# A change to a kernel

A Trainium2 kernel in Tile for eight cores. Each change is traced through the code before it is run; then its result is given, and at the end why.

## The inputs

From the reference program:

~~~python
kernel_name = 'mk_sandwich_d1_jaxref_r8_2447eb'
~~~

The reference program's inputs, by name, type and shape, before any split over the cores:

~~~text
L0_attn_x: bfloat16 [4, 512, 256]
L0_attn_w_qkv: bfloat16 [768, 256]
L0_attn_b_qkv: bfloat16 [768]
L0_attn_w_out: bfloat16 [256, 256]
L0_attn_b_out: bfloat16 [256]
L0_ffn_W1: bfloat16 [1024, 256]
L0_ffn_W2: bfloat16 [256, 1024]
L0_ffn_W3: bfloat16 [1024, 256]
~~~

## The kernel

This version passes the check below.

~~~python
from contextlib import ExitStack
import numpy as np
import ml_dtypes
import concourse.bass as bass
import concourse.tile as tile
from concourse import mybir
from concourse.replica_groups import (
    PhysicalAddress,
    get_dma_mask_from_physical,
    logical_to_physical_core_id,
)
BF = mybir.dt.bfloat16
F32 = mybir.dt.float32
ACT = mybir.ActivationFunctionType
ALU = mybir.AluOpType
NP_BF = ml_dtypes.bfloat16
EPS = 1e-5
def input_shard_spec():
    return {
        "L0_attn_x": (("core_a", "core_b"), None, None),
        "L0_ffn_W1": (("core_a", "core_b", "hbm"), None),
        "L0_ffn_W2": (("core_a", "core_b", "hbm"), None),
        "L0_ffn_W3": (("core_a", "core_b", "hbm"), None),
    }
C_ID, C_R, C_H, C_ONE, C_I32 = 0, 128, 256, 384, 448
N_CA = 448 + 8 * 256
B_MASK, B_SEL, B_CS = 0, 128, 192
N_CB = 192 + 1024
def _had(n):
    had = np.array([[1.0]])
    while had.shape[0] < n:
        had = np.block([[had, had], [had, -had]])
    return had
def _const_a():
    a = np.zeros((128, N_CA), np.float32)
    a[:, C_ID:C_ID + 128] = np.eye(128)
    for i in range(64):
        a[2 * i + 1, C_R + 2 * i] = -1.0
        a[2 * i, C_R + 2 * i + 1] = 1.0
    a[:, C_H:C_H + 128] = _had(128) / 32.0
    a[:, C_ONE:C_ONE + 16] = 1.0
    a[:, C_ONE + 48:C_ONE + 64] = 1.0
    h8 = _had(8)
    for s in range(8):
        for o in range(8):
            a[:32, C_I32 + s * 256 + o * 32:C_I32 + s * 256 + (o + 1) * 32] = h8[o, s] * np.eye(32)
    return a.astype(NP_BF)
def _rope(pos):
    freqs = 10000.0 ** (-np.arange(8, dtype=np.float64) / 8)
    th = freqs[(np.arange(128) % 16) // 2][:, None] * pos[None, :]
    return np.cos(th), np.sin(th)
def _const_cs():
    c, s = _rope(np.arange(512.0))
    return np.concatenate([c, s], axis=1).astype(NP_BF)
def _const_b():
    out = np.zeros((2, 128, N_CB), np.float32)
    for p in range(2):
        c, s_ = _rope(2.0 * np.arange(256) + p)
        odd = (np.arange(128) // 16) % 2
        for T in range(2):
            for v in range(2):
                for s, tab in enumerate((c, s_)):
                    o = B_CS + T * 512 + v * 256 + s * 128
                    out[p, :, o:o + 128] = tab[:, T * 128:(T + 1) * 128] * (odd == v)[:, None]
        m = np.arange(128)[:, None] <= 2 * np.arange(64)[None, :] + p
        out[p, :, B_MASK:B_MASK + 64] = m
        out[p, :, B_MASK + 64:B_MASK + 128] = m
        for i in range(64):
            out[p, 2 * i + p, B_SEL + i] = 1.0
    return out.astype(NP_BF)
def kernel(tc, ins, outs):
    nc = tc.nc
    x, wqkv, bqkv = ins["L0_attn_x"], ins["L0_attn_w_qkv"], ins["L0_attn_b_qkv"]
    wout, bout = ins["L0_attn_w_out"], ins["L0_attn_b_out"]
    w1, w2, w3 = ins["L0_ffn_W1"], ins["L0_ffn_W2"], ins["L0_ffn_W3"]
    out = outs[0]
    ca_d = nc.inline_tensor(_const_a(), name="const_a")
    cs_d = nc.inline_tensor(_const_cs(), name="const_cs")
    cb_d = nc.inline_tensor(_const_b(), name="const_b")
    GROUPS = [list(range(8))]
    E = mybir.EngineType
    ALL = {E.PE, E.Activation, E.DVE, E.Pool, E.SP}
    with ExitStack() as st:
        sb = st.enter_context(tc.sbuf_pool(name="sb", bufs=1))
        wk = st.enter_context(tc.sbuf_pool(name="wk", bufs=2))
        ps = st.enter_context(tc.psum_pool(name="ps", bufs=1))
        manual = ExitStack()
        manual.enter_context(tc.manual_schedule(engines=ALL))
        def psS(dt=F32, shape=(128, 2, 512)):
            return ps.tile(list(shape), dt, name="psS", tag="S", bufs=2)
        def psP(dt=F32, shape=(128, 512)):
            return ps.tile(list(shape), dt, name="psP", tag="P", bufs=2)
        def psC(dt=F32, shape=(128, 512)):
            return ps.tile(list(shape), dt, name="psC", tag="C", bufs=2)
        xk = sb.tile([128, 4, 256], BF, name="xk")
        xs = x[0, :, :].rearrange("(t p) d -> p t d", p=128)
        ca = sb.tile([128, C_I32], BF, name="ca")
        ca8 = sb.tile([32, 2048], BF, name="ca8")
        cb = sb.tile([128, N_CB], BF, name="cb")
        cs = sb.tile([128, 2, 512], BF, name="cs")
        brow = sb.tile([128, 512], BF, name="brow")
        bqk = sb.tile([128, 512], BF, name="bqk")
        bcol = sb.tile([128, 2], BF, name="bcol")
        w13 = sb.tile([128, 2, 256], BF, name="w13")
        w2c = sb.tile([32, 1024], BF, name="w2c")
        wo = sb.tile([128, 2, 256], BF, name="wo")
        borow = sb.tile([1, 256], BF, name="borow")
        xr = sb.tile([128, 2, 256], BF, name="xr")
        csv = cs_d[:, :].rearrange("p (s t) -> p s t", s=2)
        wqv = wqkv[:, :].rearrange("(two g f) d -> f g two d", f=128, g=2)
        wq = sb.tile([128, 2, 2, 256], BF, name="wq")
        wv = sb.tile([128, 2, 256], BF, name="wv")
        nc.gpsimd.memset(brow[:], 0.0)
        nc.gpsimd.memset(bqk[:], 0.0)
        nc.sync.dma_start(out=xk[:, 0:2, :], in_=xs[:, 0:2, :])
        nc.scalar.dma_start(out=ca[:, 0:256], in_=ca_d[:, 0:256])
        nc.scalar.dma_start(out=wq[:, 0, :, :], in_=wqv[:, 0, 0:2, :])
        nc.scalar.dma_start(out=wq[:, 1, :, :], in_=wqv[:, 1, 0:2, :])
        nc.scalar.preload_act_table_set("natural_log_exp_and_others")
        pid = nc.sync.partition_id()
        par = pid % 2
        cbp = cb_d[bass.ds(par, 1), :, :].rearrange("o p c -> (o p) c")
        nc.sync.dma_start(out=cb[:, 0:B_CS + 512], in_=cbp[:, 0:B_CS + 512])
        nc.sync.dma_start(out=brow[0:1, :], in_=bqkv[0:512].rearrange("(o f) -> o f", o=1))
        nc.sync.dma_start(out=cs[:, :, 0:256], in_=csv[:, :, 0:256])
        nc.sync.dma_start(out=xk[:, 2:4, :], in_=xs[:, 2:4, :])
        nc.sync.dma_start(out=w13[:, 0, :], in_=w1[:, :])
        nc.sync.dma_start(out=w13[:, 1, :], in_=w3[:, :])
        nc.sync.dma_start(out=w2c[:], in_=w2[:, :])
        nc.sync.dma_start(out=ca8[:], in_=ca_d[0:32, C_I32:])
        nc.sync.dma_start(out=wv[:], in_=wqkv[512:768, :].rearrange("(r f) d -> f r d", f=128))
        nc.sync.dma_start(out=ca[:, 256:C_I32], in_=ca_d[:, 256:C_I32])
        nc.sync.dma_start(out=cs[:, :, 256:512], in_=csv[:, :, 256:512])
        nc.sync.dma_start(out=cb[:, B_CS + 512:], in_=cbp[:, B_CS + 512:])
        nc.sync.dma_start(out=wo[:], in_=wout[:, :].rearrange("(r f) d -> f r d", f=128))
        nc.sync.dma_start(out=borow[:], in_=bout[:].rearrange("(o f) -> o f", o=1))
        with nc.allow_non_contiguous_dma(reason="small bias columns"):
            nc.sync.dma_start(out=bcol[:], in_=bqkv[512:768].rearrange("(r f) -> f r", f=128))
        nc.sync.dma_start(
            out=xr[:],
            in_=x[0, :, :].rearrange("(T q two) d -> q T two d", T=2, q=128, two=2)[:, :, bass.ds(par, 1), :].rearrange("q T o d -> q T (o d)"),
        )
        ident = ca[:, C_ID:C_ID + 128]
        warm = sb.tile([128, 512], BF, name="warm")
        nc.vector.memset(warm[:], 0.0)
        onerow = sb.tile([128, 256], BF, name="onerow")
        nc.vector.memset(onerow[:], 1.0)
        eps_t = sb.tile([128, 1], F32, name="eps_t")
        nc.vector.memset(eps_t[:], EPS)
        vp = sb.tile([128, 4, 16, 32], BF, name="vp")
        nc.gpsimd.memset(vp[:], 0.0)
        mhalf = sb.tile([128, 2], F32, name="mhalf")
        nc.gpsimd.memset(mhalf[:], -0.5)
        def warm_pe(n, p=None):
            p = psP() if p is None else p
            for _ in range(n):
                nc.tensor.matmul(p[:], warm[:, 0:128], warm[:], start=True, stop=True)
        def warm_s(n, cnt):
            for i in range(cnt):
                nc.tensor.matmul(pS[n][:, i % 2, 448:512], warm[:, 0:128], warm[:, 0:64], start=True, stop=True)
        def ln_rstd(mv, n, name):
            rs = wk.tile([128, n], F32, name="rs_" + name)
            nc.gpsimd.tensor_scalar(rs[:], mv[:, :, 1], EPS, None, ALU.add)
            nc.gpsimd.tensor_tensor(rs[:], rs[:], mhalf[:, 0:n], ALU.pow)
            return rs
        def ln_bn(src_list, name):
            n = len(src_list)
            stt = wk.tile([128, n, 6], F32, name="bst_" + name)
            mv = wk.tile([128, n, 2], F32, name="mv_" + name)
            for i, s in enumerate(src_list):
                nc.vector.bn_stats(stt[:, i, :], s)
            for i in range(n):
                nc.vector.bn_aggr(mv[:, i, :], stt[:, i, :])
            return mv
        def ln_rstd_act(mv, n, name):
            lnv = wk.tile([128, n], F32, name="lnv_" + name)
            nc.scalar.activation(lnv[:], mv[:, :, 1], ACT.Ln, bias=eps_t[:])
            rs = wk.tile([128, n], F32, name="rs_" + name)
            nc.scalar.activation(rs[:], lnv[:], ACT.Exp, scale=-0.5)
            return rs
        wT = sb.tile([128, 2, 2, 2, 256], BF, name="wT")
        def prep_wqk_mm(g):
            pw = psS(F32, (128, 2, 2, 256))
            for k in range(2):
                for w in range(2):
                    nc.tensor.matmul(pw[:, k, w, :], wq[:, g, w, k * 128:(k + 1) * 128], ca[:, C_ID:C_ID + 256], start=True, stop=True)
            return pw
        wvT = sb.tile([128, 2, 256], BF, name="wvT")
        def prep_wv():
            p = psC(BF, (128, 2, 256))
            for k in range(2):
                for r in range(2):
                    nc.tensor.transpose(p[:, k, r * 128:(r + 1) * 128], wv[:, r, k * 128:(k + 1) * 128], ident)
            return p
        def prep_bias():
            pr = lambda ap, o: ap.rearrange("p (f two) -> p f two", two=2)[:, :, o]
            nc.gpsimd.tensor_scalar(pr(bqk[0:1, :], 0), pr(brow[0:1, :], 1), -1.0, None, ALU.mult)
            nc.gpsimd.tensor_copy(pr(bqk[0:1, :], 1), pr(brow[0:1, :], 0))
        def brw(s, r):
            return (brow, bqk)[s][:, r * 128:(r + 1) * 128]
        xT = sb.tile([128, 2, 4, 192], BF, name="xT")
        idsel = cb[:, B_SEL:B_SEL + 64]
        def front_xh(T, mv, rs):
            xh = wk.tile([128, 2, 256], BF, name="xh", tag="xh")
            for i in range(2):
                nc.vector.tensor_scalar(xh[:, i, :], xk[:, 2 * T + i, :], mv[:, i, 0:1], rs[:, i:i + 1], ALU.subtract, ALU.mult)
            return xh
        def front_xT_mm(xh, i, p):
            for k in range(2):
                nc.tensor.matmul(p[:, k, 0:128], xh[:, i, k * 128:(k + 1) * 128], ident, start=True, stop=True)
                nc.tensor.matmul(p[:, k, 128:192], xh[:, i, k * 128:(k + 1) * 128], idsel, start=True, stop=True)
            return p
        kT = sb.tile([128, 2, 512], BF, name="kT")
        qT = sb.tile([128, 2, 2, 256], BF, name="qT")
        csO = [cb[:, B_CS + T * 512:B_CS + (T + 1) * 512].rearrange("p (v s t) -> p v s t", v=2, s=2) for T in range(2)]
        def q_mm(T, g, p):
            for s in range(2):
                nc.tensor.matmul(p[:, s, :], brw(s, g), onerow[:, 0:128], start=True, stop=False)
                for k in range(2):
                    nc.tensor.matmul(p[:, s, :], wT[:, g, k, 0, s * 128:(s + 1) * 128], xT[:, k, 2 * T:2 * T + 2, 128:192], start=False, stop=(k == 1))
            return p
        def q_rope1(T, g, p):
            tq = wk.tile([128, 2, 2, 128], BF, name="tq", tag="tq")
            nc.vector.tensor_tensor(tq[:], p[:].unsqueeze(1).to_broadcast([128, 2, 2, 128]), csO[T], ALU.mult)
            return tq
        def q_rope2(T, g, tq, eng):
            eng.tensor_tensor(qT[:, g, :, T * 128:(T + 1) * 128], tq[:, :, 0, :], tq[:, :, 1, :], ALU.add)
        def k_mm(T, g, p):
            for s in range(2):
                nc.tensor.matmul(p[:, s, :], brw(s, 2 + g), onerow[:], start=True, stop=False)
                for k in range(2):
                    nc.tensor.matmul(p[:, s, :], wT[:, g, k, 1, s * 128:(s + 1) * 128], xT[:, k, 2 * T:2 * T + 2, 0:128], start=False, stop=(k == 1))
            return p
        def k_rope1(T, g, p):
            tk = wk.tile([128, 2, 256], BF, name="tk", tag="tk")
            nc.vector.tensor_tensor(tk[:], p[:], cs[:, :, T * 256:(T + 1) * 256], ALU.mult)
            return tk
        def k_rope2(T, g, tk, eng):
            eng.tensor_tensor(kT[:, g, T * 256:(T + 1) * 256], tk[:, 0, :], tk[:, 1, :], ALU.add)
        def v_mm(T, p):
            for i in range(2):
                for k in range(2):
                    nc.tensor.matmul(p[:, i, :], xT[:, k, 2 * T + i, 0:128], wvT[:, k, :], start=(k == 0), stop=(k == 1))
            return p
        def v_copy(T, p):
            for v in range(2):
                nc.scalar.copy(
                    vp[:, 2 * T:2 * T + 2, :, :].rearrange("p t (h v) c -> p t h v c", v=2)[:, :, :, v, 16 * v:16 * v + 16],
                    p[:].rearrange("p t (h v c) -> p t h v c", v=2, c=16)[:, :, :, v, :],
                )
        mask2 = cb[:, B_MASK:B_MASK + 128]
        aT = sb.tile([128, 2, 256], BF, name="aT")
        onesv = [ca[:, C_ONE:C_ONE + 32], ca[:, C_ONE + 32:C_ONE + 64]]
        BLK = (
            ((1, 64, 64, 0), (0, 0, 128, 64)),
            ((0, 128, 128, 0), (1, 128, 128, 128), (3, 192, 64, 256), (2, 128, 128, 320)),
        )
        PVO = ((0, 1), (0, 1, 2, 3))
        def scores(T, g, v, pS, ip, base):
            for kt, q0, n, off in BLK[T]:
                for ii in range(2):
                    i = 2 * ip + ii
                    sl = slice(32 * i, 32 * i + 32)
                    nc.tensor.matmul(pS[:, ii, base + off:base + off + n], kT[sl, g, kt * 128:(kt + 1) * 128], qT[sl, g, v, q0:q0 + n], start=True, stop=True, tile_position=(32 * i, 0))
        def pv(T, g, v, po, pl, ips, pts, base, first, last):
            blks = {b[0]: b for b in BLK[T]}
            for kt in PVO[T]:
                _, q0, n, off = blks[kt]
                qs = slice(q0 - 128 * T, q0 - 128 * T + n)
                for w in range(2):
                    for ip, p in zip(ips, pts):
                        for ii in range(2):
                            i = 2 * ip + ii
                            sl = slice(32 * i, 32 * i + 32)
                            h = g * 8 + 2 * i + v
                            f, l = first and kt == PVO[T][0], last and kt == PVO[T][-1]
                            lhs = (vp[:, kt, h, :], onesv[v])[w]
                            nc.tensor.matmul((po, pl)[w][sl, qs], lhs, p[:, ii, base + off:base + off + n], start=f, stop=l, tile_position=(0, 32 * i))
        def normalize(T, g):
            po, pl = acc[T, g]
            rl = wk.tile([128, 128], F32, name="rl", tag="rl")
            nc.vector.reciprocal(rl[:], pl[:])
            nc.vector.tensor_tensor(aT[:, g, T * 128:(T + 1) * 128], po[:], rl[:], ALU.mult)
        STEPS = [(0, g, None, ip) for g in range(2) for ip in range(2)] + [(1, g, v, ip) for g in range(2) for v in range(2) for ip in range(2)]
        pS, pt, acc = {}, {}, {}
        def s_mm(n):
            T, g, v, ip = STEPS[n]
            pS[n] = psS()
            if T == 0:
                for v in range(2):
                    scores(0, g, v, pS[n], ip, 192 * v)
            else:
                scores(1, g, v, pS[n], ip, 0)
        def s_exp(n):
            T, g, v, ip = STEPS[n]
            w = 384 if T == 0 else 448
            p = pt[n] = wk.tile([128, 2, w], BF, name=f"pt{T}", tag=f"pt{T}", bufs=4)
            nc.scalar.activation(p[:], pS[n][:, :, 0:w], ACT.Exp, scale=0.25)
        def s_mask(n, eng):
            T, g, v, ip = STEPS[n]
            p = pt[n]
            if T == 0:
                m = p[:].rearrange("p i (v c) -> p (i v) c", v=2)[:, :, 0:128]
                eng.tensor_tensor(m, m, mask2.unsqueeze(1).to_broadcast([128, 4, 128]), ALU.mult)
            else:
                eng.tensor_tensor(p[:, :, 256:384], p[:, :, 256:384], mask2.unsqueeze(1).to_broadcast([128, 2, 128]), ALU.mult)
        def s_pv2(n):
            T, g, v, ip = STEPS[n]
            if (T, g) not in acc:
                acc[T, g] = (psP(F32, (128, 128)), psP(F32, (128, 128)))
            po, pl = acc[T, g]
            two = [pt[n - 1], pt[n]]
            if T == 0:
                for v in range(2):
                    pv(0, g, v, po, pl, [0, 1], two, 192 * v, v == 0, v == 1)
            else:
                pv(1, g, v, po, pl, [0, 1], two, 0, v == 0, v == 1)
        mine = sb.tile([128, 768], BF, name="mine")
        every = sb.tile([128, 8, 768], BF, name="every")
        def prep_w13():
            p = psS(BF, (128, 2, 1024))[:, 0, 0:512]
            for k in range(2):
                for w in range(2):
                    c = k * 256 + w * 128
                    nc.tensor.transpose(p[:, c:c + 128], w13[:, w, k * 128:(k + 1) * 128], ident)
            return p
        def prep_w2():
            pu = psS()[:, 0, 0:256]
            for s in range(8):
                nc.tensor.matmul(pu, w2c[:, s * 128:(s + 1) * 128], ca8[:, s * 256:(s + 1) * 256], start=(s == 0), stop=(s == 7))
            return pu
        def prep_w2b(u2):
            pu2 = psC(F32, (128, 256))
            nc.tensor.matmul(pu2[:], ca[:, C_H:C_H + 128], u2[:], start=True, stop=True)
            return pu2
        share = {}
        def share_start():
            share["st"] = ExitStack()
            cc = share["cc"] = share["st"].enter_context(tc.collective(replica_groups=GROUPS, shared_outs=[every[:]], sems=1))
            share["inc"] = cc.remote_dma_broadcast_einops(every[:], mine[:], remote_sem=cc.sems[0], repeat="R p f -> S p R f")
        def share_wait():
            cc = share["cc"]
            cc.wait_inc(cc.sems[0], share["inc"], acquire=[every[:]])
            share["st"].close()
        woT = sb.tile([128, 2, 256], BF, name="woT")
        brow2 = sb.tile([1, 256], BF, name="brow2")
        def prep_wo():
            p = psC(BF, (128, 2, 256))
            for k in range(2):
                for r in range(2):
                    nc.tensor.transpose(p[:, k, r * 128:(r + 1) * 128], wo[:, r, k * 128:(k + 1) * 128], ident)
            nc.vector.tensor_copy(woT[:], p[:])
        def prep_bo():
            pb = psC(F32, (1, 256))
            for k in range(2):
                nc.tensor.matmul(pb[:], bcol[:, k:k + 1], woT[:, k, :], start=(k == 0), stop=(k == 1))
            nc.vector.tensor_tensor(brow2[:], pb[:], borow[:], ALU.add)
        x1 = sb.tile([128, 2, 256], BF, name="x1")
        fin = sb.tile([128, 2, 256], BF, name="fin")
        def chain(T):
            def ln_rstd1(mv, name):
                return ln_rstd(mv, 1, name) if name != "l41" else ln_rstd_act(mv, 1, name)
            py = psC(F32, (128, 256)) if T == 0 else psP(F32, (128, 256))
            nc.tensor.matmul(py[:], onerow[0:1, 0:128], brow2[:], start=True, stop=False)
            for k in range(2):
                nc.tensor.matmul(py[:], aT[:, k, T * 128:(T + 1) * 128], woT[:, k, :], start=False, stop=(k == 1))
            mv = ln_bn([py[:]], f"l2{T}")
            rs = ln_rstd1(mv, f"l2{T}")
            yield
            t1 = wk.tile([128, 256], BF, name="t1", tag="t1")
            nc.vector.tensor_scalar(t1[:], py[:], mv[:, 0, 0:1], rs[:], ALU.subtract, ALU.mult)
            nc.vector.tensor_tensor(x1[:, T, :], t1[:], xr[:, T, :], ALU.add)
            mv = ln_bn([x1[:, T, :]], f"l3{T}")
            rs = ln_rstd1(mv, f"l3{T}")
            yield
            z = wk.tile([128, 256], BF, name="z", tag="z")
            nc.vector.tensor_scalar(z[:], x1[:, T, :], mv[:, 0, 0:1], rs[:], ALU.subtract, ALU.mult)
            pz = psC(BF, (128, 2, 128))
            for k in range(2):
                nc.tensor.transpose(pz[:, k, :], z[:, k * 128:(k + 1) * 128], ident)
            zT = wk.tile([128, 2, 128], BF, name="zT", tag="zT")
            nc.vector.tensor_copy(zT[:], pz[:])
            yield
            hid = wk.tile([128, 8, 128], BF, name="hid", tag="hid")
            for jp in range(4):
                pg = psC(F32, (128, 2, 2, 128)) if T == 0 else psS(F32, (128, 2, 2, 256))[:, :, :, 0:128]
                for w in range(2):
                    for jj in range(2):
                        for k in range(2):
                            c = k * 256 + w * 128
                            nc.tensor.matmul(pg[:, w, jj, :], every[:, 2 * jp + jj, c:c + 128], zT[:, k, :], start=(k == 0), stop=(k == 1))
                hj = hid[:, 2 * jp:2 * jp + 2, :]
                sg = wk.tile([128, 2, 128], BF, name="sg", tag="sg")
                nc.scalar.activation(sg[:], pg[:, 0, :, :], ACT.Silu)
                nc.vector.tensor_tensor(hj, pg[:, 1, :, :], sg[:], ALU.mult)
                yield
            if T == 1:
                nc.scalar.preload_act_table_set("natural_log_exp_and_others")
            pd = psC(F32, (128, 256)) if T == 0 else psP(F32, (128, 256))
            for j in range(8):
                nc.tensor.matmul(pd[:], hid[:, j, :], every[:, :, 512 + j * 32:512 + (j + 1) * 32], start=(j == 0), stop=(j == 7))
            mv = ln_bn([pd[:]], f"l4{T}")
            rs = ln_rstd1(mv, f"l4{T}")
            yield
            t2 = wk.tile([128, 256], BF, name="t2", tag="t2")
            nc.vector.tensor_scalar(t2[:], pd[:], mv[:, 0, 0:1], rs[:], ALU.subtract, ALU.mult)
            nc.vector.tensor_tensor(fin[:, T, :], t2[:], x1[:, T, :], ALU.add)
            yield
        V = nc.vector
        G = nc.gpsimd
        warm_pe(6)
        mv0 = ln_bn([xk[:, 0, :], xk[:, 1, :]], "l10")
        rs0 = ln_rstd_act(mv0, 2, "l10")
        pw0 = prep_wqk_mm(0)
        nc.scalar.copy(wT[:, 0, 0, :, :], pw0[:, 0, :, :])
        nc.scalar.copy(wT[:, 0, 1, :, :], pw0[:, 1, :, :])
        prep_bias()
        xh0 = front_xh(0, mv0, rs0)
        px0 = front_xT_mm(xh0, 0, psP(F32, (128, 2, 192)))
        px1 = front_xT_mm(xh0, 1, psP(F32, (128, 2, 192)))
        V.tensor_copy(xT[:, :, 0, :], px0[:])
        nc.scalar.copy(xT[:, :, 1, :], px1[:])
        pw1 = prep_wqk_mm(1)
        nc.scalar.copy(wT[:, 1, 0, :, :], pw1[:, 0, :, :])
        nc.scalar.copy(wT[:, 1, 1, :, :], pw1[:, 1, :, :])
        nc.scalar.preload_act_table_set("exp_and_others")
        mv1 = ln_bn([xk[:, 2, :], xk[:, 3, :]], "l11")
        rs1 = ln_rstd(mv1, 2, "l11")
        pk = k_mm(0, 0, psP(F32, (128, 2, 256)))
        pq = q_mm(0, 0, psC(F32, (128, 2, 128)))
        pk1 = k_mm(0, 1, psP(F32, (128, 2, 256)))
        pq1 = q_mm(0, 1, psC(F32, (128, 2, 128)))
        tk = k_rope1(0, 0, pk)
        tq = q_rope1(0, 0, pq)
        k_rope2(0, 0, tk, V)
        q_rope2(0, 0, tq, V)
        p13 = prep_w13()
        nc.scalar.copy(mine[:, 0:512], p13)
        pu = prep_w2()
        u2 = wk.tile([128, 256], BF, name="u2", tag="u2", bufs=1)
        nc.scalar.copy(u2[:], pu)
        s_mm(0)
        warm_s(0, 6)
        s_mm(1)
        warm_s(1, 6)
        tk1 = k_rope1(0, 1, pk1)
        tq1 = q_rope1(0, 1, pq1)
        k_rope2(0, 1, tk1, V)
        q_rope2(0, 1, tq1, V)
        pwv = prep_wv()
        s_exp(0)
        nc.scalar.copy(wvT[:], pwv[:])
        pu2 = prep_w2b(u2)
        s_mask(0, V)
        xh1 = front_xh(1, mv1, rs1)
        s_exp(1)
        nc.scalar.copy(mine[:, 512:768], pu2[:])
        share_start()
        s_mm(2)
        pv0 = v_mm(0, psC(F32, (128, 2, 256)))
        v_copy(0, pv0)
        s_mask(1, V)
        px2 = front_xT_mm(xh1, 0, psC(F32, (128, 2, 192)))
        s_exp(2)
        s_mm(3)
        nc.scalar.copy(xT[:, :, 2, :], px2[:])
        px3 = front_xT_mm(xh1, 1, psC(F32, (128, 2, 192)))
        V.tensor_copy(xT[:, :, 3, :], px3[:])
        s_pv2(1)
        s_exp(3)
        pk = k_mm(1, 0, psC(F32, (128, 2, 256)))
        pq = q_mm(1, 0, psC(F32, (128, 2, 128)))
        s_mask(2, V)
        tk = k_rope1(1, 0, pk)
        tq = q_rope1(1, 0, pq)
        k_rope2(1, 0, tk, V)
        q_rope2(1, 0, tq, V)
        s_mm(4)
        s_mask(3, V)
        s_mm(5)
        warm_s(5, 8)
        normalize(0, 0)
        pk1 = k_mm(1, 1, psC(F32, (128, 2, 256)))
        pq1 = q_mm(1, 1, psC(F32, (128, 2, 128)))
        s_pv2(3)
        s_exp(4)
        s_mask(4, G)
        tk1 = k_rope1(1, 1, pk1)
        tq1 = q_rope1(1, 1, pq1)
        pv1 = v_mm(1, psC(F32, (128, 2, 256)))
        v_copy(1, pv1)
        k_rope2(1, 1, tk1, V)
        q_rope2(1, 1, tq1, V)
        s_mm(6)
        s_exp(5)
        s_mask(5, G)
        normalize(0, 1)
        prep_wo()
        s_mm(7)
        s_exp(6)
        s_pv2(5)
        prep_bo()
        s_mm(8)
        c0 = chain(0)
        s_mask(6, V)
        s_exp(7)
        next(c0)
        s_mask(7, V)
        s_mm(9)
        s_pv2(7)
        s_exp(8)
        s_mask(8, V)
        s_mm(10)
        normalize(1, 0)
        s_exp(9)
        s_mask(9, V)
        s_mm(11)
        s_pv2(9)
        next(c0)
        s_exp(10)
        s_mask(10, V)
        s_exp(11)
        nc.scalar.preload_act_table_set("silu_and_others")
        share_wait()
        s_mask(11, V)
        s_pv2(11)
        warm_pe(2, psC())
        next(c0)
        normalize(1, 1)
        warm_pe(2, psC())
        next(c0)
        c1 = chain(1)
        next(c1)
        next(c0)
        next(c0)
        next(c1)
        next(c0)
        next(c0)
        warm_pe(3)
        next(c1)
        next(c1)
        next(c1)
        next(c0)
        for _ in c1:
            pass
        manual.close()
        fin_all = sb.tile([128, 4, 2, 2, 256], BF, name="fin_all")
        with tc.collective(replica_groups=GROUPS, shared_outs=[fin_all[:]], sems=1) as cc:
            for arm in tc.SwitchCoreId([mybir.EngineType.Pool, mybir.EngineType.SP, mybir.EngineType.Activation]):
                rank = arm.logical % 8
                node = arm.pa.node_id
                if rank == 0:
                    total = 0
                    dst = logical_to_physical_core_id(arm.logical, node)
                    for r in range(1, 8):
                        src = logical_to_physical_core_id(arm.logical + r, node)
                        total += 2 * bin(get_dma_mask_from_physical(src, dst)).count("1")
                    cc.wait_entry_barrier(synchronizes=[fin_all[:]])
                    ov = out[:, :, :].rearrange("b (T q two) d -> q (b T) two d", T=2, q=128, two=2)
                    nc.sync.dma_start(out=ov[:, 0:2, 0, :], in_=fin[:])
                    cc.wait_inc(cc.sems[0], total, acquire=[fin_all[:]])
                    fv = fin_all[:].rearrange("q b T p d -> q (b T) p d")
                    nc.scalar.dma_start(out=ov[:, 2:5, :, :], in_=fv[:, 2:5, :, :])
                    nc.sync.dma_start(out=ov[:, 0:2, 1, :], in_=fv[:, 0:2, 1, :])
                    nc.sync.dma_start(out=ov[:, 5:8, :, :], in_=fv[:, 5:8, :, :])
                else:
                    dst = logical_to_physical_core_id(arm.logical - rank, node)
                    pa = PhysicalAddress.from_phys(dst, node_id=node)
                    for T in range(2):
                        cc.remote_dma(
                            fin_all[:, rank // 2, T, rank % 2, :],
                            fin[:, T, :],
                            remote_sem=cc.sems[0],
                            pid=pa.pnc,
                            routing_id=pa.rid,
                            dma_engine_mask=get_dma_mask_from_physical(arm.pa.phys, dst),
                        )
~~~

## The check

Each version is built for the chip and then run in the instruction-level simulator with its race detector on. The run must end, and the outputs must be finite and agree with the reference within bounds. A version can fail by a data race, a semaphore race, a deadlock, NaN or inf, wrong values, a read of memory that it has not written, or a refusal by the build. The simulator fills memory that was never written with NaN and refuses most reads of bytes that still belong to an earlier tile. Tile gives a tile its slot at its first write; tiles of one tag take their slots in the order in which the code first writes them, while other ready work may be reordered; a deadlock over slots is found when the kernel is built.

## Change 1, to the kernel above

~~~diff
--- before.py
+++ after.py
@@ -88,10 +88,8 @@
         manual.enter_context(tc.manual_schedule(engines=ALL))
         def psS(dt=F32, shape=(128, 2, 512)):
             return ps.tile(list(shape), dt, name="psS", tag="S", bufs=2)
-        def psP(dt=F32, shape=(128, 512)):
-            return ps.tile(list(shape), dt, name="psP", tag="P", bufs=2)
-        def psC(dt=F32, shape=(128, 512)):
-            return ps.tile(list(shape), dt, name="psC", tag="C", bufs=2)
+        def psB(dt=F32, shape=(128, 512)):
+            return ps.tile(list(shape), dt, name="psB", tag="B", bufs=4)
         xk = sb.tile([128, 4, 256], BF, name="xk")
         xs = x[0, :, :].rearrange("(t p) d -> p t d", p=128)
         ca = sb.tile([128, C_I32], BF, name="ca")
@@ -152,7 +150,7 @@
         mhalf = sb.tile([128, 2], F32, name="mhalf")
         nc.gpsimd.memset(mhalf[:], -0.5)
         def warm_pe(n, p=None):
-            p = psP() if p is None else p
+            p = psB() if p is None else p
             for _ in range(n):
                 nc.tensor.matmul(p[:], warm[:, 0:128], warm[:], start=True, stop=True)
         def warm_s(n, cnt):
@@ -186,12 +184,6 @@
                     nc.tensor.matmul(pw[:, k, w, :], wq[:, g, w, k * 128:(k + 1) * 128], ca[:, C_ID:C_ID + 256], start=True, stop=True)
             return pw
         wvT = sb.tile([128, 2, 256], BF, name="wvT")
-        def prep_wv():
-            p = psC(BF, (128, 2, 256))
-            for k in range(2):
-                for r in range(2):
-                    nc.tensor.transpose(p[:, k, r * 128:(r + 1) * 128], wv[:, r, k * 128:(k + 1) * 128], ident)
-            return p
         def prep_bias():
             pr = lambda ap, o: ap.rearrange("p (f two) -> p f two", two=2)[:, :, o]
             nc.gpsimd.tensor_scalar(pr(bqk[0:1, :], 0), pr(brow[0:1, :], 1), -1.0, None, ALU.mult)
@@ -307,7 +299,7 @@
         def s_pv2(n):
             T, g, v, ip = STEPS[n]
             if (T, g) not in acc:
-                acc[T, g] = (psP(F32, (128, 128)), psP(F32, (128, 128)))
+                acc[T, g] = (psB(F32, (128, 128)), psB(F32, (128, 128)))
             po, pl = acc[T, g]
             two = [pt[n - 1], pt[n]]
             if T == 0:
@@ -317,22 +309,24 @@
                 pv(1, g, v, po, pl, [0, 1], two, 0, v == 0, v == 1)
         mine = sb.tile([128, 768], BF, name="mine")
         every = sb.tile([128, 8, 768], BF, name="every")
-        def prep_w13():
-            p = psS(BF, (128, 2, 1024))[:, 0, 0:512]
+        def prep_tr():
+            p = psB(BF, (128, 1024))
             for k in range(2):
                 for w in range(2):
                     c = k * 256 + w * 128
                     nc.tensor.transpose(p[:, c:c + 128], w13[:, w, k * 128:(k + 1) * 128], ident)
+            for k in range(2):
+                for r in range(2):
+                    c = 512 + k * 256 + r * 128
+                    nc.tensor.transpose(p[:, c:c + 128], wv[:, r, k * 128:(k + 1) * 128], ident)
             return p
         def prep_w2():
-            pu = psS()[:, 0, 0:256]
+            pu = psB(F32, (128, 2, 256))
             for s in range(8):
-                nc.tensor.matmul(pu, w2c[:, s * 128:(s + 1) * 128], ca8[:, s * 256:(s + 1) * 256], start=(s == 0), stop=(s == 7))
+                nc.tensor.matmul(pu[:, 0, :], w2c[:, s * 128:(s + 1) * 128], ca8[:, s * 256:(s + 1) * 256], start=(s == 0), stop=(s == 7))
             return pu
-        def prep_w2b(u2):
-            pu2 = psC(F32, (128, 256))
-            nc.tensor.matmul(pu2[:], ca[:, C_H:C_H + 128], u2[:], start=True, stop=True)
-            return pu2
+        def prep_w2b(u2, pu):
+            nc.tensor.matmul(pu[:, 1, :], ca[:, C_H:C_H + 128], u2[:], start=True, stop=True)
         share = {}
         def share_start():
             share["st"] = ExitStack()
@@ -345,13 +339,13 @@
         woT = sb.tile([128, 2, 256], BF, name="woT")
         brow2 = sb.tile([1, 256], BF, name="brow2")
         def prep_wo():
-            p = psC(BF, (128, 2, 256))
+            p = psB(BF, (128, 2, 256))
             for k in range(2):
                 for r in range(2):
                     nc.tensor.transpose(p[:, k, r * 128:(r + 1) * 128], wo[:, r, k * 128:(k + 1) * 128], ident)
             nc.vector.tensor_copy(woT[:], p[:])
         def prep_bo():
-            pb = psC(F32, (1, 256))
+            pb = psB(F32, (1, 256))
             for k in range(2):
                 nc.tensor.matmul(pb[:], bcol[:, k:k + 1], woT[:, k, :], start=(k == 0), stop=(k == 1))
             nc.vector.tensor_tensor(brow2[:], pb[:], borow[:], ALU.add)
@@ -360,7 +354,7 @@
         def chain(T):
             def ln_rstd1(mv, name):
                 return ln_rstd(mv, 1, name) if name != "l41" else ln_rstd_act(mv, 1, name)
-            py = psC(F32, (128, 256)) if T == 0 else psP(F32, (128, 256))
+            py = psB(F32, (128, 256)) if T == 0 else psB(F32, (128, 256))
             nc.tensor.matmul(py[:], onerow[0:1, 0:128], brow2[:], start=True, stop=False)
             for k in range(2):
                 nc.tensor.matmul(py[:], aT[:, k, T * 128:(T + 1) * 128], woT[:, k, :], start=False, stop=(k == 1))
@@ -375,7 +369,7 @@
             yield
             z = wk.tile([128, 256], BF, name="z", tag="z")
             nc.vector.tensor_scalar(z[:], x1[:, T, :], mv[:, 0, 0:1], rs[:], ALU.subtract, ALU.mult)
-            pz = psC(BF, (128, 2, 128))
+            pz = psB(BF, (128, 2, 128))
             for k in range(2):
                 nc.tensor.transpose(pz[:, k, :], z[:, k * 128:(k + 1) * 128], ident)
             zT = wk.tile([128, 2, 128], BF, name="zT", tag="zT")
@@ -383,7 +377,7 @@
             yield
             hid = wk.tile([128, 8, 128], BF, name="hid", tag="hid")
             for jp in range(4):
-                pg = psC(F32, (128, 2, 2, 128)) if T == 0 else psS(F32, (128, 2, 2, 256))[:, :, :, 0:128]
+                pg = psB(F32, (128, 2, 2, 128)) if T == 0 else psS(F32, (128, 2, 2, 256))[:, :, :, 0:128]
                 for w in range(2):
                     for jj in range(2):
                         for k in range(2):
@@ -396,7 +390,7 @@
                 yield
             if T == 1:
                 nc.scalar.preload_act_table_set("natural_log_exp_and_others")
-            pd = psC(F32, (128, 256)) if T == 0 else psP(F32, (128, 256))
+            pd = psB(F32, (128, 256)) if T == 0 else psB(F32, (128, 256))
             for j in range(8):
                 nc.tensor.matmul(pd[:], hid[:, j, :], every[:, :, 512 + j * 32:512 + (j + 1) * 32], start=(j == 0), stop=(j == 7))
             mv = ln_bn([pd[:]], f"l4{T}")
@@ -416,118 +410,112 @@
         nc.scalar.copy(wT[:, 0, 1, :, :], pw0[:, 1, :, :])
         prep_bias()
         xh0 = front_xh(0, mv0, rs0)
-        px0 = front_xT_mm(xh0, 0, psP(F32, (128, 2, 192)))
-        px1 = front_xT_mm(xh0, 1, psP(F32, (128, 2, 192)))
+        px0 = front_xT_mm(xh0, 0, psB(F32, (128, 2, 192)))
+        px1 = front_xT_mm(xh0, 1, psB(F32, (128, 2, 192)))
         V.tensor_copy(xT[:, :, 0, :], px0[:])
         nc.scalar.copy(xT[:, :, 1, :], px1[:])
         pw1 = prep_wqk_mm(1)
         nc.scalar.copy(wT[:, 1, 0, :, :], pw1[:, 0, :, :])
         nc.scalar.copy(wT[:, 1, 1, :, :], pw1[:, 1, :, :])
-        nc.scalar.preload_act_table_set("exp_and_others")
         mv1 = ln_bn([xk[:, 2, :], xk[:, 3, :]], "l11")
         rs1 = ln_rstd(mv1, 2, "l11")
-        pk = k_mm(0, 0, psP(F32, (128, 2, 256)))
-        pq = q_mm(0, 0, psC(F32, (128, 2, 128)))
-        pk1 = k_mm(0, 1, psP(F32, (128, 2, 256)))
-        pq1 = q_mm(0, 1, psC(F32, (128, 2, 128)))
+        pk = k_mm(0, 0, psB(F32, (128, 2, 256)))
+        pq = q_mm(0, 0, psB(F32, (128, 2, 128)))
+        ptr = prep_tr()
+        nc.scalar.copy(mine[:, 0:512], ptr[:, 0:512])
+        nc.scalar.copy(wvT[:], ptr[:, 512:1024].rearrange("p (k f) -> p k f", k=2))
         tk = k_rope1(0, 0, pk)
         tq = q_rope1(0, 0, pq)
         k_rope2(0, 0, tk, V)
         q_rope2(0, 0, tq, V)
-        p13 = prep_w13()
-        nc.scalar.copy(mine[:, 0:512], p13)
-        pu = prep_w2()
-        u2 = wk.tile([128, 256], BF, name="u2", tag="u2", bufs=1)
-        nc.scalar.copy(u2[:], pu)
+        pk1 = k_mm(0, 1, psB(F32, (128, 2, 256)))
+        pq1 = q_mm(0, 1, psB(F32, (128, 2, 128)))
+        xh1 = front_xh(1, mv1, rs1)
         s_mm(0)
-        warm_s(0, 6)
+        warm_s(0, 4)
         s_mm(1)
-        warm_s(1, 6)
+        warm_s(1, 4)
         tk1 = k_rope1(0, 1, pk1)
         tq1 = q_rope1(0, 1, pq1)
+        s_exp(0)
+        px2 = front_xT_mm(xh1, 0, psB(F32, (128, 2, 192)))
+        px3 = front_xT_mm(xh1, 1, psB(F32, (128, 2, 192)))
+        nc.scalar.copy(xT[:, :, 2, :], px2[:])
+        nc.scalar.copy(xT[:, :, 3, :], px3[:])
         k_rope2(0, 1, tk1, V)
         q_rope2(0, 1, tq1, V)
-        pwv = prep_wv()
-        s_exp(0)
-        nc.scalar.copy(wvT[:], pwv[:])
-        pu2 = prep_w2b(u2)
+        s_exp(1)
+        pv0 = v_mm(0, psB(F32, (128, 2, 256)))
+        v_copy(0, pv0)
         s_mask(0, V)
-        xh1 = front_xh(1, mv1, rs1)
-        s_exp(1)
-        nc.scalar.copy(mine[:, 512:768], pu2[:])
+        s_mask(1, V)
+        pu = prep_w2()
+        s_mm(2)
+        u2 = wk.tile([128, 256], BF, name="u2", tag="u2", bufs=1)
+        nc.scalar.copy(u2[:], pu[:, 0, :])
+        s_exp(2)
+        pk = k_mm(1, 0, psB(F32, (128, 2, 256)))
+        pq = q_mm(1, 0, psB(F32, (128, 2, 128)))
+        s_mm(3)
+        prep_w2b(u2, pu)
+        nc.scalar.copy(mine[:, 512:768], pu[:, 1, :])
         share_start()
-        s_mm(2)
-        pv0 = v_mm(0, psC(F32, (128, 2, 256)))
-        v_copy(0, pv0)
-        s_mask(1, V)
-        px2 = front_xT_mm(xh1, 0, psC(F32, (128, 2, 192)))
-        s_exp(2)
-        s_mm(3)
-        nc.scalar.copy(xT[:, :, 2, :], px2[:])
-        px3 = front_xT_mm(xh1, 1, psC(F32, (128, 2, 192)))
-        V.tensor_copy(xT[:, :, 3, :], px3[:])
-        s_pv2(1)
         s_exp(3)
-        pk = k_mm(1, 0, psC(F32, (128, 2, 256)))
-        pq = q_mm(1, 0, psC(F32, (128, 2, 128)))
-        s_mask(2, V)
         tk = k_rope1(1, 0, pk)
         tq = q_rope1(1, 0, pq)
         k_rope2(1, 0, tk, V)
         q_rope2(1, 0, tq, V)
+        s_pv2(1)
         s_mm(4)
+        s_mm(5)
+        pv1 = v_mm(1, psB(F32, (128, 2, 256)))
+        v_copy(1, pv1)
+        s_exp(4)
+        s_mask(2, V)
         s_mask(3, V)
-        s_mm(5)
-        warm_s(5, 8)
         normalize(0, 0)
-        pk1 = k_mm(1, 1, psC(F32, (128, 2, 256)))
-        pq1 = q_mm(1, 1, psC(F32, (128, 2, 128)))
+        pk1 = k_mm(1, 1, psB(F32, (128, 2, 256)))
         s_pv2(3)
-        s_exp(4)
+        pq1 = q_mm(1, 1, psB(F32, (128, 2, 128)))
+        s_exp(5)
         s_mask(4, G)
+        s_mm(6)
+        s_mask(5, G)
+        normalize(0, 1)
         tk1 = k_rope1(1, 1, pk1)
         tq1 = q_rope1(1, 1, pq1)
-        pv1 = v_mm(1, psC(F32, (128, 2, 256)))
-        v_copy(1, pv1)
         k_rope2(1, 1, tk1, V)
         q_rope2(1, 1, tq1, V)
-        s_mm(6)
-        s_exp(5)
-        s_mask(5, G)
-        normalize(0, 1)
+        s_exp(6)
+        s_mm(7)
         prep_wo()
-        s_mm(7)
-        s_exp(6)
+        s_exp(7)
         s_pv2(5)
+        s_mm(8)
         prep_bo()
-        s_mm(8)
         c0 = chain(0)
         s_mask(6, V)
-        s_exp(7)
-        next(c0)
         s_mask(7, V)
+        s_exp(8)
+        next(c0)
         s_mm(9)
         s_pv2(7)
-        s_exp(8)
+        s_exp(9)
         s_mask(8, V)
         s_mm(10)
         normalize(1, 0)
-        s_exp(9)
         s_mask(9, V)
+        s_exp(10)
         s_mm(11)
         s_pv2(9)
         next(c0)
-        s_exp(10)
+        s_exp(11)
         s_mask(10, V)
-        s_exp(11)
         nc.scalar.preload_act_table_set("silu_and_others")
         share_wait()
         s_mask(11, V)
         s_pv2(11)
-        warm_pe(2, psC())
-        next(c0)
         normalize(1, 1)
-        warm_pe(2, psC())
         next(c0)
         c1 = chain(1)
         next(c1)
@@ -538,6 +526,9 @@
         next(c0)
         warm_pe(3)
         next(c1)
+        next(c1)
+        next(c1)
+        next(c0)
         next(c1)
         next(c1)
         next(c0)
~~~

### Trace

1. Hunks in order.
 - psP and psC, two slots each, become psB: tag "B", bufs=4, one bank per tile. Tag "S" is unchanged.
 - `warm_pe` takes psB by default.
 - `prep_wv` goes, and its transposes move into `prep_tr`.
 - `acc` tiles come from psB.
 - `prep_tr` writes one BF (128,1024) tile: w13 at columns 0:512, wv at 512:1024.
 - `prep_w2` accumulates in `pu[:, 0, :]` of a psB (128,2,256) tile, and `prep_w2b` writes `pu[:, 1, :]`.
 - `prep_wo`, `prep_bo` and the `chain` tiles py, pz, pg (T=0) and pd use psB.
 - The main order is rewritten: one activation-table preload goes, some warm matmuls go, and px2/px3, pv0, pu, pv1 and the exps move.
 - In the tail, three `next` calls are added after the first `next(c1)` that follows `warm_pe(3)`, and one earlier `next(c0)` goes.

2. PSUM space. S is two slots of 128 x 2 x 512 fp32, 4 KiB per partition, so 2 x 2 banks = 4. B is four slots of 2 KiB = 4 banks. The sum is 8, exactly what the chip has. The BF (128,1024) tile is 2048 bytes, exactly one bank.

3. Leftover names. Do psP, psC, `prep_wv` or `prep_w13` survive anywhere? The calls in `chain`, `acc`, `prep_wo`, `prep_bo` and the main body are all replaced, and both `warm_pe(2, psC())` lines are removed. `ptr`, `pu` and `u2` are bound before use. No stale name remains.

4. Can the B slots deadlock? `manual_schedule(engines=ALL)` is entered around this body. First writes numbered, with the tile four earlier:
 - 1 warm, 2 px0, 3 px1, 4 pk. 5 pq takes 1's slot; 6 ptr takes px0's, read by `V.tensor_copy` above; 7 pk1 takes px1's, copied above.
 - 8 pq1 takes pk's slot. `tk = k_rope1(0, 0, pk)` stands before it.
 - 9 px2 takes pq's (tq above). 10 px3 takes ptr's (both copies above). 11 pv0 takes pk1's and 12 pu takes pq1's (tk1 and tq1 above).
 - 13 pk and 14 pq take px2's and px3's, copied above. 15 po takes pv0's (v_copy above), and 16 pl takes pu's.

5. The long-lived pu. Its last reader is `nc.scalar.copy(mine[:, 512:768], pu[:, 1, :])`, which stands before `s_pv2(1)`, the first writer of tile 16. Its ACT predecessor `s_exp(2)` needs `s_mm(2)`, which PE issues before `prep_w2b`; `s_mm(3)` needs the S slot freed by `s_exp(1)`. Every wait points backwards in the text, so no cycle forms here.

6. The middle is the tightest.
 - 17 pv1 takes pk's slot. 18 pk1 takes pq's.
 - 19 and 20, the accumulators of (0,1), take 15's and 16's; `normalize(0, 0)` precedes.
 - 21 pq1 takes pv1's slot, released by `v_copy(1, pv1)`. Four tiles are then live: 18, 19, 20, 21.
 - The next B tile is `prep_wo` (22), in 20's slot, after `normalize(0, 1)`. Nothing asks for a fifth slot before a reader.
 - 23 and 24 follow `normalize(0, 1)`. 25 pb takes pq1's slot and 26 py takes 22's.

7. The end. 27 and 28, accumulators of (1,1), come after `normalize(1, 0)`. 29 pz takes 23's slot. 30 py of chain 1 takes 26's, whose t1 was emitted at the second `next(c0)`. 31 and 32 (jp 0, 1) take 27's and 28's; `normalize(1, 1)` is above. 33 takes pz's; 34 takes 30's, and chain 1's t1 is emitted by the `next(c1)` before jp 2. 35 warm, 36 pz, 37 pd0 and 38 pd1 take 31 to 34, all read by then. Every claimed slot has its reader emitted earlier.

8. S slots: pw0, pw1, then steps 0 to 11. `s_mm(n)` follows `s_exp(n-2)` here: s_mm(2) and s_mm(3) follow s_exp(1); s_mm(4) and s_mm(5) follow s_exp(3); s_mm(6) follows s_exp(5); s_mm(8) follows s_exp(7); s_mm(11) follows s_exp(10). Tag pt1 has four slots: s_exp(8) reuses step 4's, read by `s_pv2(5)` above; s_exp(10) reuses step 6's, read by `s_pv2(7)` above. It closes.

9. Producers before readers.
 - s_mm(0) needs the g=0 ropes, emitted above. s_mm(2) follows `k_rope2(0, 1...)`; s_mm(4) follows the (1,0) ropes; s_mm(8) follows the (1,1) ropes.
 - `v_mm(0)` reads wvT, copied from ptr long before. `v_mm(1)` and `k_mm(1,0)` read xT 2 and 3, copied after px3.
 - Masks 0,1 precede s_pv2(1); 2,3 precede s_pv2(3); 4,5 precede s_pv2(5); 6,7 precede s_pv2(7); 8,9 precede s_pv2(9); 10,11 precede s_pv2(11).
 - chain(0) needs aT for T=0, woT and brow2: both normalizes, `prep_wo` and `prep_bo` precede its first `next`.

10. Does `prep_w2b` spoil pu's first half? The Trainium skill's PSUM page says a starting matmul clears the whole bank's bits on the quadrants it writes, but not the data. The accumulation in half 0 ends with s == 7, and `u2` copies it out before `prep_w2b`, which takes `u2[:]` as operand. That dependency also keeps PE's write behind ACT's read of the same bank. Values stay right.

11. The transposes in ptr. They never accumulate, so clearing bits is harmless; each writes an even, unit-step run of 128. Layout k*256 + r*128 from 512 matches `rearrange("p (k f) -> p k f", k=2)` into wvT. Columns k*256 + w*128 match what chain reads from `every`.

12. The removed `exp_and_others` preload. The active set is then `natural_log_exp_and_others`, which by the Trainium skill's ScalarE page holds both exp and ln, with copy in every set. All twelve exps precede the silu preload, so no exp runs under a set lacking it.

13. Generator counts. chain has nine yields. c0: three `next` through pz, four for jp 0 to 3, then one for pd and one for t2: nine. c1: py, t1, z, jp 0, jp 1, jp 2, jp 3 by `next`, and the `for` runs pd and t2. hid has two slots for two chains. `fin` is complete before the gather.

14. Sharing. `mine` 0:512 and 512:768 are both written before `share_start()`. `share_wait()` still precedes the first read of `every`, in jp 0. The semaphore and count are untouched.

15. warm_s writes columns 448:512, while steps 0 and 1 use 0:384 and s_exp reads 0:384; the bits it clears belong to finished groups. Four trips touch both banks twice.

16. Weighing: no fault was met. The riskiest access is pq1 (1,1) with four B tiles live, closed by `v_copy(1, pv1)` above it; next is the shared pu bank, closed by the u2 dependency. The forecast is a pass.

Verdict before the run: it passes the check (chance of passing: 88 in 100).

### Result

The version passed the check.

## Why change 1 passed

A near version read memory that it had not written, or went out of bounds:

~~~text
concourse.bass_interp.WorkerFailure: Worker process crashed during simulation: 1 (exit code 1)
Worker 1 raised RuntimeError: Attempt to read data for sbuf tensor fin_166 (id: 37) accessed memory that's partially uninitialized
~~~

From that version to this one:

~~~diff
--- before.py
+++ after.py
@@ -530,4 +530,7 @@
         next(c1)
         next(c0)
+        next(c1)
+        next(c1)
+        next(c0)
         for _ in c1:
             pass
~~~

The easiest place to break is the tail, where the two `chain` generators are advanced by hand. `chain` has nine yields: py, x1, zT, four jp, pd, and the last one after `nc.vector.tensor_tensor(fin[:, T, :], t2[:], x1[:, T, :], ALU.add)`. Each generator must be driven to the end, or its half of `fin` is never written. In the passing version c0 gets three `next(c0)` before `c1 = chain(1)` (the third stands just after `normalize(1, 1)`), four between that line and `warm_pe(3)`, and two in the tail: nine. c1 gets seven by `next`, and `for _ in c1:` runs the rest.

The near version lacks `next(c1)`, `next(c1)`, `next(c0)` in the tail. Its c1 still finishes, because the `for` loop drains whatever is left. Its c0 has only eight calls, so it stops after pd and `fin[:, 0, :]` is never written. The message names `fin_166` as "partially uninitialized", which fits a missing T=0 half; the reader is likely a send or store from `fin`. The restored final `next(c0)` prevents it. The rule is from the code: a generator runs only as far as it is advanced, and nothing drains c0.

The B slots hold too, each reader being emitted before the tile four later.

On a chip. No chip run of this version is shown, and a pass in the simulator leaves that open.

The trace in hindsight. Step 13 decides it: nine yields, nine calls for c0, and `for` for c1; recounted, both agree. Step 16 ranks `pq1` as riskiest, but the near run shows the c0 count was the thin place.

Step 8 is false as a list: "pw0, pw1, then steps 0 to 11" omits four `psS` tiles, the T=1 `pg` of jp 0 to 3. They close as well: the first two take the slots of steps 10 and 11, read by `s_exp(10)` and `s_exp(11)`, and the later two follow the `sg` and `hj` reads. Step 12's "all twelve exps" counts only the `s_exp` calls: `ln_rstd_act` also runs an Exp for "l10" and for "l41", and the "l41" one comes after the silu preload; its conclusion holds because `chain(1)` preloads `natural_log_exp_and_others` again before it.

The numbered B tiles, 1 to 38, recount correctly. The pass settles the slot-deadlock doubts of steps 4 to 8 and, in the simulator, the shared `pu` bank of step 10. No step rested on left-out lines.

To carry over. When a change moves hand-placed `next` calls between interleaved generators, count the yields and the calls of each one, and note which generator a final loop drains: the other must reach its last write by explicit calls.
